# A change to a kernel

A Trainium2 kernel in raw Bass. Each change is traced through the code before it is run; then its result is given, and at the end why.

## The inputs

The reference program's inputs, by name, type and shape:

~~~text
x: float32 [8, 128, 512]
itok_B_2_6: int32 [8]
L0_cond_W_gate: float32 [1376, 512]
L0_cond_W_up: float32 [1376, 512]
L0_cond_W_down: float32 [512, 1376]
L0_cond_A_gate: float32 [1, 16, 16, 512]
L0_cond_B_gate: float32 [1, 16, 1376, 16]
L0_cond_A_up: float32 [1, 16, 16, 512]
L0_cond_B_up: float32 [1, 16, 1376, 16]
L0_cond_A_down: float32 [1, 16, 16, 1376]
L0_cond_B_down: float32 [1, 16, 512, 16]
L0_ffn_ln_w: float32 [512]
L0_ffn_gate_w: float32 [1792, 512]
L0_ffn_up_w: float32 [1792, 512]
L0_ffn_down_w: float32 [512, 1792]
~~~

## The kernel

This version passes the check below. Parts that the changes do not touch are left out, as marked.

~~~python
from contextlib import ExitStack
import concourse.bass as bass
from concourse import mybir
TOK, H, R, RANK, B = 1024, 512, 16, 16, 8
P = 128
KT = H // P
FC, FF = 11, 14
CH = 512
CR = 1376 - (FC - 1) * P
NC, NF = FC - 1, FF
G1, G2 = NC, NC + NF
S1, S2 = G1 - 2, G1 + NF - 4
KS = 96
# ... lines 14 to 20 stand in the diff
X11, X21, X22, XT1, XT2, XT3, XT4 = range(7)
# ... lines 22 to 32 stand in the diff
    ctx = ExitStack()
    with ctx:
        def sb(name, shape, dt, where=ctx):
            return where.enter_context(nc.sbuf_tensor(name, shape, dt))
        def sem(name):
            return ctx.enter_context(nc.semaphore(name))
        def v32(ap):
            return ap.bitcast(f32)
        ones = sb("ones", [P, P], f32r)
        mask = sb("mask", [P, CH], f32)
# ... lines 43 to 45 left out
        idx = sb("idx", [1, B], i32)
        xs = sb("xs", [P, 7, 2, 2, CH], f32r)
        wraw = sb("wraw", [P, 2, 4, 256], f32)
        wsum = sb("wsum", [P, 4, 256], f32)
        ws = sb("ws", [P, 2, 7, 2, 256], f32r)
        with ExitStack() as way:
            tadd = sb("tadd", [64, CH], f32, way)
            tsum = sb("tsum", [64, CH], f32, way)
            bdr = sb("bdr", [64, 2, H], f32, way)
        with ExitStack() as way:
            sb("skip_t", [P, 2, CH], f32, way)
# ... lines 57 to 62 stand in the diff
        wdr = sb("wdr", [P, 2, H], f32)
        with ExitStack() as way:
            raw0 = sb("bgu_raw0", [P, 4, CHUNK[0]], f32, way)
# ... lines 66 to 74 left out
        with ExitStack() as way:
            sb("skip_0c", [P, TOK], f32, way)
            xa0 = sb("xa0", [P, KT, CH], f32, way)
            xa1 = sb("xa1", [P, KT, CH], f32, way)
# ... lines 79 to 85 stand in the diff
            xsum_f = sb("xsum_f", [P, 4, 2, CH], f32, way)
            sb("skip_6", [P, 3, TOK], f32, way)
            nx1 = sb("nx1", [P, KT, CH], f32, way)
            nx0 = sb("nx0", [P, KT, CH], f32, way)
            sqr = sb("sqr", [P, 2, CH], f32, way)
        with ExitStack() as way:
            sb("skip_11", [P, 11, TOK], f32, way)
            ad_raw = sb("ad_raw", [P, B, FC * RANK], f32, way)
        act = sb("act", [P, FF, TOK], f32)
# ... lines 95 to 103 stand in the diff
        N_BANK = [bank[0], bank[3]]
        DA_BANK, DB_BANK, DG_BANK = [bank[3], bank[7]], [bank[0], bank[2]], [bank[5], bank[1]]
        xa, nx = [xa0, xa1], [nx0, nx1]
# ... lines 107 to 115 stand in the diff
        vraw = wdr[:, :, :].rearrange("p a n -> p (a n)").rearrange("p (c m) -> p c m", m=256)
        jraw = wraw[:, :, :, :].rearrange("p a b n -> p (a b) n")
# ... lines 118 to 122 left out
        def act_at(f, t):
            return act[:, f, t * CH:(t + 1) * CH]
# ... lines 125 to 145 left out
        def w_of(g):
            return g + 2 if g < S1 else g + 4
        def unit_act(n):
            i, t = UNITS[n]
# ... lines 150 to 159 stand in the diff
        s_ad_ld, s_bd_ld = sem("ad_loaded"), sem("bd_loaded")
# ... lines 161 to 169 stand in the diff
        s_wsum = sem("w_sums")
        s_wahi, s_wbhi, s_walo, s_wblo = sem("w_blocks_hi"), sem("w_sums_hi"), sem("w_blocks_lo"), sem("w_sums_lo")
        s_q1, s_g, s_p4, s_p6, s_q2, s_p3, s_p7, s_l22 = (sem(n) for n in (
            "q1_done", "g_done", "p4_done", "p6_done", "q2_done", "p3_done", "p7_done", "l22_done"))
        s_ca, s_cm, s_cu = sem("q1_copied"), sem("g_copied"), sem("u2_copied")
        s_c11, s_c21 = [sem("c11_silu"), sem("c11_act")], [sem("c21_silu"), sem("c21_act")]
        s_s12, s_s22 = sem("c12_silu"), sem("c22_silu")
        s_c12, s_b22, s_l22r = sem("c12_summed"), sem("c22_summed"), sem("c22_with_lora")
# ... lines 178 to 186 left out
        s_ug, s_uu, s_us, s_um = sem("unit_gate"), sem("unit_up"), sem("unit_silu"), sem("unit_act")
        s_z, s_pre, s_res = sem("last_product"), sem("residual_with_copy"), sem("residual_added")
        s_v_ld, s_vsum, s_vhi, s_vlo = sem("v_loaded"), sem("v_sums"), sem("v_hi"), sem("v_lo")
        s_j_ld, s_jhi, s_jlo = sem("j_loaded"), sem("j_hi"), sem("j_lo")
        s_dsum, s_dca, s_dcm, s_dcu = sem("down_sums"), sem("down_q1_copied"), sem("down_g_copied"), sem("down_u2_copied")
        XC = {n: i + 1 for i, n in enumerate(("a0", "a1", "b0", "b1", "12", "22", "t1", "t2", "t3", "t4"))}
        XF = {n: i + 1 for i, n in enumerate(("11", "21", "12", "22", "t1", "t2", "t3", "t4"))}
        T_SLOT = (XT1, XT2, XT3, XT4)
        block = ctx.enter_context(nc.Block())
# ... lines 196 to 205 stand in the diff
                    sp.wait_ge(s_tlo, 2)
                if n >= 2:
                    sp.wait_ge(s_wdlo, n - 1)
                sp.dma_start(wdr[:, n % 2, :], wd_in[n]).then_inc(s_wd_ld[n % 2], 16)
            def load_stack(c):
# ... lines 211 to 213 left out
                for b in range(B):
                    row = RANK * (b % 2)
                    sp.dma_start(raw[c % 2][row:row + RANK, b // 2, 0:CHUNK[c]],
                                 bgu_in[ds(which[b], 1), :, first:first + CHUNK[c]].rearrange("o r m -> (o r) m")
                                 ).then_inc(s_raw_ld[c % 2], 16)
# ... lines 219 to 235 stand in the diff
            load_w(3)
            sp.dma_start(lnw[:, :], lnw_in[:, :]).then_inc(s_lnw, 16)
            load_w(4)
# ... lines 239 to 245 stand in the diff
            load_w(6)
            load_stack(4)
# ... lines 248 to 265 left out
            def load_v(k):
                if k >= 1:
                    sp.wait_ge(s_vlo, k)
                sp.dma_start(vraw, vs_in[k].rearrange("p (a m) -> p a m", a=4)).then_inc(s_v_ld, 16)
            load_v(0)
            for g in range(S1, S2 - 2):
                load_w(w_of(g + 2))
                if g > S1 and (g - S1) % 2 == 0:
                    load_v((g - S1) // 2)
# ... lines 275 to 282 stand in the diff
                if j == 0:
                    sp.wait_ge(s_c22f, S2 // 2)
                    sp.wait_ge(s_c12f, S2 // 2)
                    for h in range(4):
                        sp.dma_start(xres[:, h, :], xT_in[1, :, h, :]).then_inc(s_xr_ld[h], 16)
# ... lines 288 to 300 left out
            for h in range(3):
                sp.wait_ge(s_out[h], 32)
# ... lines 303 to 311 stand in the diff
                                    pattern=[[-RANK, 4], [0, P]], channel_multiplier=1).then_inc(s_mask, 1)
# ... lines 313 to 318 stand in the diff
            nc.gpsimd.memset(v32(tneg[KS:P, :, :]), 0.0).then_inc(s_pad, 1)
            pool.wait_ge(s_p4, S1)
            for t in range(2):
                nc.gpsimd.memset(v32(bd[t][KS:P, :, :]), 0.0).then_inc(s_pad_d, 1)
                nc.gpsimd.memset(v32(td[t][KS:P, :]), 0.0).then_inc(s_pad_d, 1)
        @block.scalar
        def _(a):
# ... lines 326 to 336 stand in the diff
                w_free(j)
# ... lines 338 to 344 stand in the diff
                    a.wait_ge(s_wsum, 3 * g + 3)
                    copy(ws[:, j % 2, 3:7, 0, :], wsum[:, :, :]).then_inc(s_wbhi, 1)
            def ca(j):
# ... lines 348 to 355 stand in the diff
            def cm(j):
                a.wait_ge(s_g, j + 1)
# ... lines 358 to 361 left out
                copy(mu[:, j % 2, 0, :], G_BANK[j % 2][:, :]).then_inc(s_cm, 1)
# ... lines 363 to 369 left out
            def silu(out_ap, in_ap, scale=1.0):
                return nc.scalar.activation(out_ap, in_ap, ACT.Silu, scale=scale)
# ... lines 372 to 388 left out
            def stack_hi(c, t):
                if t == 0:
                    a.wait_ge(s_raw_ld[c % 2], 16 * B * (c // 2 + 1))
                    if c == 2:
                        a.wait_ge(s_uu, 4)
                    elif c >= 3:
                        a.wait_ge(s_p4, 2 * c - 4)
                part = (slice(2 * t, 2 * t + 2), slice(0, CHUNK[c]))
                copy(stk[c % 2][0:32, part[0], part[1]], raw[c % 2][0:32, part[0], part[1]]).then_inc(s_stkhi, 1)
                copy(stk[c % 2][64:KS, part[0], part[1]], raw[c % 2][0:32, part[0], part[1]]).then_inc(s_stkhi, 1)
            def unit_silu(n):
# ... lines 400 to 406 stand in the diff
                copy(flat[32:64, :], raw).then_inc(s_thi, 1)
            def t_neg():
                a.wait_ge(s_tlo, 1)
# ... lines 410 to 416 stand in the diff
                    a.wait_ge(s_stklo, 2 * len(CHUNK))
                elif n == 3:
                    a.wait_ge(s_p4, S1)
                copy(wdc[:, n, 0, :], wdr[:, n % 2, :]).then_inc(s_wdhi, 1)
            def hi_v(k):
                a.wait_ge(s_vsum, 4 * k + 4)
                copy(vs[:, k, :, 0, :], vraw).then_inc(s_vhi, 1)
            def hi_j(n):
# ... lines 425 to 430 left out
                copy(ws[:, j % 2, k, 0, :], jraw[:, k, :]).then_inc(s_jhi, 1)
            def act_c_ready(eng, u):
# ... lines 433 to 440 stand in the diff
                    eng.wait_ge((s_c21[1], s_c22f)[t], n // 2)
# ... lines 442 to 449 left out
            def hi_down(i):
# ... lines 451 to 463 left out
                copy(slot_f(i, 0), down_op(i)).then_inc(s_ahi, 1)
            def copy_q1():
                a.wait_ge(s_use, product_end(0))
                for i in range(2):
                    copy(DB_BANK[i][:, :], DA_BANK[i][:, :]).then_inc(s_dca, 1)
            def copy_g():
                a.wait_ge(s_use, product_end(1))
                a.wait_ge(s_wblo, G2)
                for i in range(2):
                    copy(dm5[:, i, :], DG_BANK[i][:, :]).then_inc(s_dcm, 1)
            def copy_u2():
                a.wait_ge(s_use, product_end(2))
                a.wait_ge(s_vlo, KF)
                for i in range(2):
                    copy(du2[:, i, :], DB_BANK[i][:, :]).then_inc(s_dcu, 1)
            def hi_ad():
                a.wait_ge(s_ad_ld, 16 * B)
# ... lines 481 to 492 left out
            def td_add(t):
                a.wait_ge(s_t, t + 1)
                for q in range(2):
                    half = slice(256 * q, 256 * q + 256)
# ... lines 497 to 507 left out
            def square(m):
# ... lines 509 to 516 left out
                to = third if (t, h) == (1, 2) else sqr[:, min(h, 1), :]
# ... lines 518 to 524 left out
            def rsqrt(t):
# ... lines 526 to 531 left out
                nc.scalar.activation(rt[:, 1, :], N_BANK[t][:, :], ACT.Abs_reciprocal_sqrt, bias=eps[:, 0:1], scale=1.0 / H
# ... lines 533 to 581 stand in the diff
            def group(j, last):
# ... lines 583 to 692 left out
            nc.scalar.dma_start(out[0, :, 3, 256:CH], xres_0(3)[:, 256:CH]).then_inc(s_out[3], 16)
        @block.vector
        def _(v):
            def sub(out_ap, raw, part):
# ... lines 697 to 706 stand in the diff
                v.wait_ge(s_wsum, 3 * g + 1)
                nc.vector.tensor_tensor(wsum[:, 2, :], wsum[:, 1, :], raw_w[:, 1, :], ALU.add).then_inc(s_wsum, 1)
# ... lines 709 to 719 stand in the diff
            def c12(j):
# ... lines 721 to 723 left out
                to = part if j % 2 == 0 else u2
                nc.vector.tensor_tensor(to, u2, G_BANK[j % 2][:, :], ALU.add).then_inc(s_c12, 1)
# ... lines 726 to 729 left out
            def c22_sum(j):
# ... lines 731 to 733 left out
                to = part if j % 2 == 0 else m5
# ... lines 735 to 759 left out
            def lo_x(ph, value, out_ap, raw, part):
                v.wait_ge(s_xhi[ph], value)
                sub(out_ap, raw, part).then_inc(s_xlo[ph], 1)
            def stack_lo(c, t):
                v.wait_ge(s_stkhi, 4 * c + 2 * t + 2)
                part = (slice(2 * t, 2 * t + 2), slice(0, CHUNK[c]))
                sub(stk[c % 2][32:64, part[0], part[1]], raw[c % 2][0:32, part[0], part[1]],
                    stk[c % 2][0:32, part[0], part[1]]).then_inc(s_stklo, 1)
            def unit_mul(n):
                v.wait_ge(s_us, n + 1)
# ... lines 770 to 790 stand in the diff
            def sums_v(k):
                v.wait_ge(s_v_ld, 16 * (k + 1))
                for q, (to, more) in enumerate(((3, 0), (0, 1), (1, 3), (2, 1))):
                    if q >= 1:
                        v.wait_ge(s_vsum, 4 * k + q)
                    nc.vector.tensor_tensor(vraw[:, to, :], vraw[:, to, :], vraw[:, more, :], ALU.add).then_inc(s_vsum, 1)
# ... lines 797 to 850 left out
            def td_sum(t):
# ... lines 852 to 855 left out
                for q in range(2):
                    rows, half = slice(32 * q, 32 * q + 32), slice(256 * q, 256 * q + 256)
                    nc.vector.tensor_tensor(tadd[rows, half], tadd[rows, half], T_BANK[t][rows, half], ALU.add
                                            ).then_inc(s_tsum, 1)
                for q in range(2):
                    rows, half = slice(32 * q, 32 * q + 32), slice(256 * q, 256 * q + 256)
# ... lines 862 to 868 left out
            def add_square(t, h):
# ... lines 870 to 876 left out
                more = third if (t, h) == (1, 2) else sqr[:, 1, :]
# ... lines 878 to 915 left out
            def x_sum(ph, i):
                x0, x1, s = (xa0, xa1, xsum_c) if ph == 0 else (nx0, nx1, xsum_f)
                if i == 0:
                    nc.vector.tensor_tensor(s[:, 0], x0[:, 0:2, :], x1[:, 0:2, :], ALU.subtract).then_inc(s_xsum[ph], 1)
                else:
                    v.wait_ge(s_xsum[ph], min(i, 2))
                    half = (x1[:, 2:4, :], x0[:, 0:2, :], x0[:, 2:4, :])[i - 1]
                    nc.vector.scalar_tensor_tensor(s[:, i], s[:, min(i - 1, 1)], -1.0, half, ALU.mult, ALU.subtract
                                                   ).then_inc(s_xsum[ph], 1)
            def lo_t(ph, i):
                lo_x(ph, (XC, XF)[ph][f"t{i + 1}"], xs[:, T_SLOT[i], 1], (xsum_c, xsum_f)[ph][:, i], xs[:, T_SLOT[i], 0])
# ... lines 927 to 980 stand in the diff
                    c22_sum(j - 1)
# ... lines 982 to 1129 left out
        def _(pe):
            mm = nc.tensor.matmul
            def product(z, j, w, c, start):
                for k in range(2):
                    for s, r in PASSES:
                        ins = mm(z[:, :], ws[:, j % 2, w, s, k * P:(k + 1) * P], xs[:, c, r, k, :],
                                 start=(start and k == 0 and s == 0 and r == 0), stop=(k == 1 and s == 1),
                                 skip_group_check=True)
                return ins
            def lora(z, c, cols, g, t, neg=False, alone=False):
                t_op = tneg[:, g, :] if neg else tgu[:, t, g, :]
                m = cols.stop - cols.start
                for q in range(2):
                    half = slice(256 * q, 256 * q + 256)
                    ins = mm(z[0:m, half], stk[c % 2][:, 2 * t + q, cols], t_op[:, half],
                             start=(alone and q == 0), stop=(q == 1), skip_group_check=True)
                return ins
            def group_lora(z, j, i, t, neg=False, alone=False):
# ... lines 1148 to 1168 stand in the diff
            def p4(j):
                pe.wait_ge(s_b22, j + 1)
                if j in (0, S1):
                    pe.wait_ge(s_xlo[j // S1], (XC, XF)[j // S1]["t4"])
# ... lines 1173 to 1191 left out
            def group_loras(j):
                pe.wait_ge(s_stklo, 2 * (1 + j // 2) + 2)
                group_lora(A_BANK[j % 2], j, 0, 0).then_inc(s_q2, 1)
                group_lora(G_BANK[j % 2], j, 0, 1).then_inc(s_p3, 1)
                if j >= 1:
# ... lines 1197 to 1203 stand in the diff
                if j in (0, S1):
                    pe.wait_ge(s_xlo[j // S1], (XC, XF)[j // S1]["t3"])
                product(B_BANK[j % 2], j, WS3, XT3, False).then_inc(s_p7, 1)
# ... lines 1207 to 1217 left out
            def x_op(k, t, part):
                return xs[:, ((X11, X12), (X21, X22))[k // 2][t], part, k % 2, :]
            def conv(z, j, i, t, ks=range(KT)):
                for k in ks:
                    if k == 2 and (j, i, t) == (G1, 0, 1):
                        pe.wait_ge(s_xlo[1], XF["22"])
                    w = ((W11, W12), (W21, W22))[i][k // 2]
                    for s, r in PASSES:
                        ins = mm(z[:, :], ws[:, j % 2, w, s, (k % 2) * P:(k % 2) * P + P], x_op(k, t, r),
                                 start=(k == 0 and s == 0 and r == 0), stop=(k == KT - 1 and s == 1), skip_group_check=True)
                return ins
            def unit_lora(n, g):
                i, t = UNITS[n]
                first = 256 + 256 * g + P * i
                return lora(UNIT_BANK[n][g], 0, slice(first, first + P), g, t)
            pe.wait_ge(s_warm, 1)
# ... lines 1234 to 1291 stand in the diff
                for s, r in PASSES:
                    ins = mm(z[:, :], wd[:, s, h * P:(h + 1) * P], x[r],
# ... lines 1294 to 1306 left out
            def lora_c(t, h):
                for q in range(2):
                    half = slice(256 * q, 256 * q + 256)
# ... lines 1310 to 1388 left out
            close(1)
# ... lines 1390 to 1397 stand in the diff
            sum_squares(1, 0)
            sum_squares(1, 1)
            conv(UNIT_BANK[4][0], G1, 0, 0, range(3, KT)).then_inc(s_ug, 1)
            conv(UNIT_BANK[4][1], G1 + 1, 0, 0).then_inc(s_uu, 1)
            pe.wait_ge(s_tsum, 4)
            conv(UNIT_BANK[5][0], G1, 1, 0).then_inc(s_ug, 1)
# ... lines 1404 to 1412 left out
            def down_item(i, tiles=range(2)):
                p, k = i // KF, i % KF
                for h in tiles:
                    for s, r in PASSES:
                        ins = mm(DOWN[p][3][h][:, :], down_w(i, s)[:, h * P:(h + 1) * P], slot_f(i, r),
                                 start=(p < 2 and k == 0 and s == 0 and r == 0), stop=(k == KF - 1 and s == 1),
                                 skip_group_check=True)
# ... lines 1420 to 1452 left out
def kernel(**inputs):
# ... lines 1454 to 1464 left out
    def groups(gate, up, apart):
        return np.stack([pairs(gate, apart), pairs(up, apart)], 1).reshape(2 * apart, P, 4 * 256)
    seq_b = [(0, 10), (1, 10)] + [(g, p + 5 * i) for p in range(5) for g in range(2) for i in range(2)]
    x = arr("x").reshape(TOK, H)
    wg, wu = arr("L0_cond_W_gate"), arr("L0_cond_W_up")
    short = np.stack([wg[NC * P:], wu[NC * P:]])
# ... lines 1471 to 1478 left out
    feeds = {
# ... lines 1480 to 1486 stand in the diff
        "vj_in": np.stack([blocks[b].transpose(1, 0, 2) for b in ((0, 0), (0, 1), (1, 1))]).reshape(3, P, KF * 256),
        "agu_in": a_gu.reshape(2, R, RANK, KT, P).transpose(1, 4, 0, 3, 2).reshape(R, P, 2 * KT * RANK),
# ... lines 1489 to 1501 left out
~~~

## The check

Each version is built for the chip and then run in the instruction-level simulator with its race detector on. The run must end, and the outputs must be finite and agree with the reference within bounds. A version can fail by a data race, a semaphore race, a deadlock, NaN or inf, wrong values, a read of memory that it has not written, or a refusal by the build. The simulator fills memory that was never written with NaN and refuses most reads of bytes that still belong to an earlier tile.

## Change 1, to the kernel above

~~~diff
--- before.py
+++ after.py
@@ -14,7 +14,7 @@
 CHUNK = (768, 512, 512, 512, 512)
 NORM_EPS = 1e-5
 LORA_SCALE = 0.5
-WARM = 8
+WARM = 10
 ORDER_C = [0, 5, 1, 6, 2, 7, 3, 8, 4, 9, 10]
 KF = FF // 2
 J_AT = (0, 3, 5)
@@ -22,11 +22,11 @@
 X12 = XT4
 W11, W12, W22, WS3, WS1, WS2, WS4 = range(7)
 W21 = WS3
-UNITS = ((0, 0), (0, 1), (1, 0), (1, 1), (0, 0), (1, 0), (0, 1), (1, 1))
+UNITS = ((0, 0), (1, 0), (0, 1), (1, 1)) * 2
 PASSES = ((0, 0), (0, 1), (1, 0))
 RING_C = (XT1, XT2, X22, XT3, XT4)
 RING_F = (X11, XT1, XT2, X21, X22, XT3, XT4)
-def build(nc, xT_in, idx_in, wsh_in, wgu_in, wd_in, vs_in, vj_in, agu_in, bgu_in, ad_in, bd_in, lnw_in, out):
+def build(nc, xT_in, idx_in, wsh_in, w0_in, wgu_in, wd_in, vs_in, vj_in, agu_in, bgu_in, ad_in, bd_in, lnw_in, out):
     f32, f32r, i32 = mybir.dt.float32, mybir.dt.float32r, mybir.dt.int32
     ALU, ACT = mybir.AluOpType, mybir.ActivationFunctionType
     ds = bass.ds
@@ -57,6 +57,8 @@
             rt = sb("rt", [P, 2, CH], f32, way)
         with ExitStack() as way:
             xres = sb("xres", [P, 4, CH], f32, way)
+        with ExitStack() as way:
+            wsh_lo = sb("short_w_lo", [P, KT * 2 * 2 * P], f32r, way)
         mu = sb("mu", [P, 2, 2, CH], f32)
         with ExitStack() as way:
             traw = sb("traw", [64, 4, 256], f32, way)
@@ -79,7 +81,8 @@
             sb("skip_5", [P, TOK], f32, way)
             xsum_c = sb("xsum_c", [P, 4, 2, CH], f32, way)
             sb("skip_10", [P, TOK], f32, way)
-            ag = sb("ag", [P, 2, 2, KT, P], f32r, way)
+            w0_3 = sb("first_w_3", [P, 2, 4 * P], f32r, way)
+            sb("skip_12c", [P, TOK], f32, way)
             agu_raw = sb("agu_raw", [P, B, 2, KT, RANK], f32, way)
         with ExitStack() as way:
             sb("skip_0", [P, 2, TOK], f32, way)
@@ -95,9 +98,8 @@
         bank = [ctx.enter_context(nc.psum_tensor(f"bank{i}", [P, CH], f32)) for i in range(8)]
         A_BANK, B_BANK, G_BANK = [bank[0], bank[1]], [bank[2], bank[4]], [bank[5], bank[6]]
         L_BANK = bank[7]
-        SHORT_BANK = [[bank[5], bank[6]], [bank[7], bank[4]]]
-        TA_BANK = [bank[3], bank[1]]
-        UNIT_BANK = [(bank[0], bank[2]), (bank[3], bank[1]), (bank[5], bank[6]), (bank[7], bank[4]),
+        SHORT_BANK = [[bank[0], bank[5]], [bank[3], bank[1]]]
+        UNIT_BANK = [(bank[3], bank[1]), (bank[6], bank[4]), (bank[2], bank[7]), (bank[6], bank[4]),
                      (bank[0], bank[2]), (bank[1], bank[4]), (bank[5], bank[7]), (bank[6], bank[3])]
         Y_BANK = [[bank[0], bank[1], bank[2], bank[3]], [bank[4], bank[5], bank[6], bank[7]]]
         T_BANK = [bank[7], bank[1]]
@@ -107,9 +109,19 @@
         raw, stk = [raw0, raw1], [stk0, stk1]
         wsh_raw = xsum_c[:, 0, :, :].rearrange("p a b -> p (a b)")[:, 0:2 * KT * CR].rearrange(
             "p (k g m) -> p k g m", g=2, k=KT)
-        wsh = xs[:, XT1, :, :, :].rearrange("p s k n -> p (s k n)").rearrange(
-            "p (s k g m) -> p s k g m", s=2, g=2, k=KT)
-        wsh_pad = xs[:, XT1, :, :, :].rearrange("p s k n -> p (s k n)").rearrange("p (x m) -> p x m", m=P)[:, :, CR:P]
+        w0_flat = ws[:, 1, :, :, :].rearrange("p c s m -> p (c s m)")[:, 0:6 * 4 * P].rearrange("p (k s x) -> p k s x", k=3, s=2)
+        w0_raw = wraw[:, :, :, :].rearrange("p a b n -> p (a b n)").rearrange("p (k x) -> p k x", k=KT)
+        wsh = [part.rearrange("p (k g q m) -> p k g q m", k=KT, g=2, q=2)
+               for part in (xs[:, XT3, :, :, :].rearrange("p s k n -> p (s k n)"), wsh_lo[:, :])]
+        wsh_w = [part.rearrange("p k g q m -> p (k g) q m")[:, :, :, 0:CR] for part in wsh]
+        raw_kg = wsh_raw.rearrange("p k g m -> p (k g) m").unsqueeze(2).to_broadcast([P, 2 * KT, 2, CR])
+        def w0(s, k):
+            return w0_flat[:, k, s, :] if k < 3 else w0_3[:, s, :]
+        def w0_tile(s, k, g, i):
+            return w0(s, k)[:, (2 * g + i) * P:(2 * g + i + 1) * P]
+        def lora_a(s, b):
+            at = CR + RANK * (b % 2)
+            return wsh[s][:, :, :, b % 4 // 2, at:at + RANK].rearrange("p k g r -> p g k r")
         ws_flat = [ws[:, t, :, :, :].rearrange("p c s m -> p (c s m)") for t in range(2)]
         bd = [flat[:, 4 * CH:6 * CH].rearrange("p (q n) -> p q n", q=2) for flat in ws_flat]
         td = [flat[:, 6 * CH:7 * CH] for flat in ws_flat]
@@ -150,10 +162,10 @@
             return act_at((0, 5, 0, 7)[i + 2 * (n // 4)], t)
         s_idx, s_lnw, s_lnws, s_mask, s_warm = sem("idx_loaded"), sem("lnw_loaded"), sem("lnw_scaled"), sem("mask_made"), sem("warm_made")
         s_maskr = sem("mask_repeated")
-        s_wsh_pad, s_pad, s_pad_d = sem("short_w_padding_zero"), sem("padding_zero"), sem("down_lora_padding_zero")
+        s_act_pad, s_pad, s_pad_d = sem("short_act_padding_zero"), sem("padding_zero"), sem("down_lora_padding_zero")
         s_table = sem("table_touched")
         s_x0_ld, s_x1_ld = [sem(f"x_half_0_loaded_{k}") for k in range(3)], [sem(f"x_half_1_loaded_{k}") for k in range(2)]
-        s_wsh_ld, s_agu_ld = [sem("short_w_loaded_0"), sem("short_w_loaded_1")], sem("agu_loaded")
+        s_w0_ld, s_wsh_ld, s_agu_ld = [sem(f"first_w_loaded_{k}") for k in range(KT)], sem("short_w_loaded"), sem("agu_loaded")
         s_w_ld = [sem("w_loaded_even"), sem("w_loaded_odd")]
         s_raw_ld = [sem("bgu_loaded_0"), sem("bgu_loaded_1")]
         s_wd_ld = [sem("wd_loaded_even"), sem("wd_loaded_odd")]
@@ -161,9 +173,10 @@
         s_xr_ld = [sem(f"xres_loaded_{i}") for i in range(4)]
         s_x0r_ld = [sem(f"xres_0_loaded_{i}") for i in range(4)]
         s_out = [sem(f"out_stored_{i}") for i in range(4)]
-        s_wsh_hi0, s_wsh_hi, s_wsh_lo, s_short = sem("short_w_hi_0"), sem("short_w_hi"), sem("short_w_lo"), sem("short_projected")
+        s_w0hi0, s_w0hi, s_w0lo = sem("first_w_hi_0"), sem("first_w_hi"), sem("first_w_lo")
+        s_wsh_hi, s_wsh_lo, s_short = sem("short_w_hi"), sem("short_w_lo"), sem("short_projected")
         s_xhi, s_xlo, s_xsum = ([sem(f"x_{w}_{ph}") for ph in "cf"] for w in ("hi", "lo", "sum"))
-        s_agu_hi, s_agu_lo, s_ta = sem("agu_hi"), sem("agu_lo"), sem("t_projected")
+        s_agu_hi, s_agu_lo = sem("agu_hi"), sem("agu_lo")
         s_stkhi, s_stklo = sem("stack_hi"), sem("stack_lo")
         s_tm, s_thi, s_tlo, s_tneg = sem("t_masked"), sem("t_hi"), sem("t_lo"), sem("t_negated")
         s_shl, s_shs, s_shm = sem("short_with_lora"), sem("short_silu"), sem("short_act")
@@ -196,10 +209,12 @@
         @block.sync
         def _(sp):
             def load_w(j):
-                if j >= 2:
-                    sp.wait_ge(s_walo, j - 1)
-                    sp.wait_ge(s_wblo, j - 1)
-                sp.dma_start(wraw[:, j % 2, :, :], wgu_in[j].rearrange("p (a m) -> p a m", a=4)
+                if j < 4:
+                    sp.wait_ge(s_w0lo, (2, 4)[j - 2])
+                else:
+                    sp.wait_ge(s_walo, j - 3)
+                    sp.wait_ge(s_wblo, j - 3)
+                sp.dma_start(wraw[:, j % 2, :, :], wgu_in[j - 2].rearrange("p (a m) -> p a m", a=4)
                              ).then_inc(s_w_ld[j % 2], 16)
             def load_wd(n):
                 if n == 0:
@@ -219,17 +234,14 @@
             sp.dma_start(xa0[:, 0, :], xT_in[0, :, 0, :]).then_inc(s_x0_ld[0], 16)
             sp.dma_start(xa0[:, 1, :], xT_in[0, :, 1, :]).then_inc(s_x0_ld[1], 16)
             sp.dma_start(xa0[:, 2:4, :], xT_in[0, :, 2:4, :]).then_inc(s_x0_ld[2], 16)
-            sp.dma_start(idx[:, :], idx_in[:, :]).then_inc(s_idx, 16)
-            for k in range(2):
-                sp.dma_start(xa1[:, 2 * k:2 * k + 2, :], xT_in[1, :, 2 * k:2 * k + 2, :]).then_inc(s_x1_ld[k], 16)
-            load_w(0)
-            load_w(1)
             sp.wait_ge(s_idx, 16)
             which = []
             for b in range(B):
                 which.append(sp.value_load(idx[0:1, b:b + 1], min_val=0, max_val=R - 1))
                 sp.dma_start(agu_raw[:, b], agu_in[ds(which[b], 1)].rearrange(
                     "o p (g k r) -> (o p) g k r", g=2, k=KT)).then_inc(s_agu_ld, 16)
+            for k in range(2):
+                sp.dma_start(xa1[:, 2 * k:2 * k + 2, :], xT_in[1, :, 2 * k:2 * k + 2, :]).then_inc(s_x1_ld[k], 16)
             load_stack(0)
             load_w(2)
             load_stack(1)
@@ -239,7 +251,8 @@
             load_stack(2)
             load_w(5)
             load_stack(3)
-            sp.wait_ge(s_ta, 2)
+            sp.wait_ge(s_agu_lo, B)
+            sp.wait_ge(s_uu, 4)
             for b in range(B):
                 sp.dma_start(ad_raw[:, b, :], ad_in[ds(which[b], 1)].rearrange("o p f -> (o p) f")
                              ).then_inc(s_ad_ld, 16)
@@ -275,8 +288,8 @@
             load_v(KF - 2)
             for j in range(3):
                 if j == 0:
-                    sp.wait_ge(s_walo, G2)
-                    sp.wait_ge(s_wblo, G2)
+                    sp.wait_ge(s_walo, G2 - 2)
+                    sp.wait_ge(s_wblo, G2 - 2)
                 else:
                     sp.wait_ge(s_jlo, KF * j)
                 sp.dma_start(jraw[:, 0:KF, :], vj_in[j].rearrange("p (k m) -> p k m", k=KF)).then_inc(s_j_ld, 16)
@@ -303,9 +316,7 @@
             sp.wait_ge(s_out[3], 48)
         @block.gpsimd
         def _(pool):
-            nc.gpsimd.memset(v32(wsh_pad), 0.0).then_inc(s_wsh_pad, 1)
             m = mask[0:64, :].rearrange("p (b n) -> p b n", b=4)
-            pool.wait_ge(s_wsh_pad, 1)
             nc.gpsimd.memset(mask[0:64, :], LORA_SCALE).then_inc(s_mask, 1)
             pool.wait_ge(s_mask, 1)
             nc.gpsimd.affine_select(out=m, in_=m, compare_op=ALU.is_ge, fill=0.0, base=0,
@@ -313,6 +324,8 @@
             pool.wait_ge(s_mask, 2)
             nc.gpsimd.affine_select(out=m, in_=m, compare_op=ALU.is_ge, fill=0.0, base=RANK - 1,
                                     pattern=[[RANK, 4], [0, P]], channel_multiplier=-1).then_inc(s_mask, 1)
+            pool.wait_ge(s_w0hi0, 1)
+            nc.gpsimd.memset(act[CR:P, FC - 1, :], 0.0).then_inc(s_act_pad, 1)
             nc.gpsimd.memset(v32(tgu[KS:P, :, :, :]), 0.0).then_inc(s_pad, 1)
             nc.gpsimd.memset(v32(stk0[KS:P, :, :]), 0.0).then_inc(s_pad, 1)
             nc.gpsimd.memset(v32(stk1[KS:P, :, :]), 0.0).then_inc(s_pad, 1)
@@ -326,11 +339,11 @@
             def copy(out_ap, in_ap, scale=1.0):
                 return nc.scalar.activation(out_ap, in_ap, ACT.Copy, scale=scale)
             def w_free(j):
-                a.wait_ge(s_w_ld[j % 2], 16 * (j // 2 + 1))
-                if j in (2, G1 + 2):
-                    a.wait_ge(s_ug, 4 if j < G1 else 8)
+                a.wait_ge(s_w_ld[j % 2], 16 * (j // 2))
+                if j == G1 + 2:
+                    a.wait_ge(s_ug, 8)
                 elif j in (3, G1 + 3):
-                    a.wait_ge(s_uu, 4 if j < G1 else 8)
+                    a.wait_ge(s_uu, 4 if j == 3 else 8)
                 elif j >= 4:
                     a.wait_ge(s_p4, j - 3 if j < G1 + 4 else j - 5)
             def hi_a(j):
@@ -338,7 +351,7 @@
                 copy(ws[:, j % 2, 0:3, 0, :], wraw[:, j % 2, 1:4, :]).then_inc(s_wahi, 1)
             def hi_b(j):
                 w_free(j)
-                if j in (0, 1, G1, G1 + 1):
+                if j in (G1, G1 + 1):
                     copy(ws[:, j % 2, W21, 0, :], wraw[:, j % 2, 0, :]).then_inc(s_wbhi, 1)
                 else:
                     g = j - 2 if j < G1 else j - 4
@@ -348,8 +361,10 @@
                 a.wait_ge(s_q1, j + 1)
                 if j >= 2:
                     a.wait_ge(s_c21[j % 2], j // 2)
-                if j in (0, S1):
-                    a.wait_ge(s_um, 1 if j == 0 else 5)
+                if j == 0:
+                    a.wait_ge(s_us, 3)
+                elif j == S1:
+                    a.wait_ge(s_um, 5)
                 elif j in (1, S1 + 1):
                     a.wait_ge(s_um, 4 if j == 1 else 6)
                 copy(B_BANK[j % 2][:, :], A_BANK[j % 2][:, :]).then_inc(s_ca, 1)
@@ -400,7 +415,7 @@
                 a.wait_ge(s_ug, n + 1)
                 silu(unit_act(n), UNIT_BANK[n][0][:, :]).then_inc(s_us, 1)
             def t_hi(t):
-                a.wait_ge(s_tm, 4 * t + 4)
+                a.wait_ge(s_tm, 2 * t + 2)
                 flat = tgu[:, t, :, :].rearrange("p g n -> p (g n)")
                 raw = traw[32 * t:32 * t + 32, :, :].rearrange("p a n -> p (a n)")
                 copy(flat[0:32, :], raw).then_inc(s_thi, 1)
@@ -410,7 +425,7 @@
                 copy(tneg[0:KS, :, :], v32(tgu[0:KS, 0, :, :]), -1.0).then_inc(s_tneg, 1)
             def short_silu(t):
                 a.wait_ge(s_shl, t + 1)
-                silu(act_at(10, t), SHORT_BANK[t][0][:, :]).then_inc(s_shs, 1)
+                silu(act_at(10, t)[0:CR, :], SHORT_BANK[t][0][0:CR, :]).then_inc(s_shs, 1)
             def hi_wd(n):
                 a.wait_ge(s_wd_ld[n % 2], 16 * (n // 2 + 1))
                 if n == 0:
@@ -433,8 +448,9 @@
                 t, n = u // 11, u % 11
                 if n == 10:
                     eng.wait_ge(s_shm, t + 1)
+                    eng.wait_ge(s_act_pad, 1)
                 elif n < 2:
-                    eng.wait_ge(s_um, 1 + t + 2 * n)
+                    eng.wait_ge(s_um, 1 + 2 * t + n)
                 elif n % 2 == 0:
                     eng.wait_ge((s_c11[1], s_c12f)[t], n // 2)
                 else:
@@ -533,49 +549,59 @@
                                      ).then_inc(s_rs, 1)
             def hi_x(ph, c, raw):
                 copy(xs[:, c, 0, :, :], raw).then_inc(s_xhi[ph], 1)
-            nc.scalar.dma_start(wsh_raw[:, 0], wsh_in[:, 0]).then_inc(s_wsh_ld[0], 16)
+            def load_w0(k):
+                nc.scalar.dma_start(w0_raw[:, k], w0_in[k]).then_inc(s_w0_ld[k], 16)
+            def hi_agu(b):
+                copy(lora_a(0, b), agu_raw[:, b]).then_inc(s_agu_hi, 1)
+            load_w0(0)
+            nc.scalar.dma_start(idx[:, :], idx_in[:, :]).then_inc(s_idx, 16)
             a.wait_ge(s_warm, 2)
             silu(stat[:, 1:2], stat[:, 0:1]).then_inc(s_table, 1)
-            nc.scalar.dma_start(wsh_raw[:, 1:KT], wsh_in[:, 1:KT]).then_inc(s_wsh_ld[1], 16)
+            for k in range(1, KT):
+                load_w0(k)
+            nc.scalar.dma_start(wsh_raw, wsh_in).then_inc(s_wsh_ld, 16)
             for k in range(KT):
+                if k >= 1:
+                    a.wait_ge(s_w0_ld[k], 16)
+                    copy(w0(0, k), w0_raw[:, k]).then_inc(s_w0hi, 1)
                 if k < 3:
                     a.wait_ge(s_x0_ld[k], 16)
                 copy(xs[:, (X11, X21)[k // 2], 0, k % 2, :], xa0[:, k, :]).then_inc(s_xhi[0], 1)
-                if k == 0:
-                    a.wait_ge(s_wsh_ld[1], 16)
-                    copy(wsh[:, 0, 1:KT, :, 0:CR], wsh_raw[:, 1:KT]).then_inc(s_wsh_hi, 1)
+            a.wait_ge(s_wsh_ld, 16)
+            for q in range(2):
+                copy(wsh_w[0][:, :, q, :], raw_kg[:, :, q, :]).then_inc(s_wsh_hi, 1)
+            a.wait_ge(s_agu_ld, 16 * B)
+            for b in range(4):
+                hi_agu(b)
             a.wait_ge(s_x1_ld[0], 16)
             hi_x(0, X12, xa1[:, 0:2, :])
             a.wait_ge(s_x1_ld[1], 16)
             hi_x(0, X22, xa1[:, 2:4, :])
-            hi_a(0)
-            hi_b(0)
-            a.wait_ge(s_agu_ld, 16 * B)
-            for b in range(B):
-                to = ag[:, b // 4, 0, :, :].rearrange("p k (g b r) -> p g k b r", g=2, b=4)
-                copy(to[:, :, :, b % 4, :], agu_raw[:, b]).then_inc(s_agu_hi, 1)
-            hi_a(1)
-            hi_b(1)
             stack_hi(0, 0)
+            a.wait_ge(s_xsum[0], 1)
+            hi_x(0, T_SLOT[0], xsum_c[:, 0])
+            a.wait_ge(s_short, 1)
+            for b in range(4, B):
+                hi_agu(b)
             t_hi(0)
-            stack_hi(0, 1)
-            t_hi(1)
-            a.wait_ge(s_short, 2)
-            for i in range(3):
-                a.wait_ge(s_xsum[0], i + 1)
-                hi_x(0, T_SLOT[i], xsum_c[:, i])
-                if i == 1:
-                    short_silu(0)
-                    short_silu(1)
+            a.wait_ge(s_xsum[0], 2)
+            hi_x(0, T_SLOT[1], xsum_c[:, 1])
             unit_silu(0)
             unit_silu(1)
+            short_silu(0)
+            stack_hi(0, 1)
+            hi_a(2)
             t_neg()
+            hi_b(2)
+            t_hi(1)
             stack_hi(1, 0)
+            a.wait_ge(s_short, 2)
+            a.wait_ge(s_xsum[0], 3)
+            hi_x(0, T_SLOT[2], xsum_c[:, 2])
             unit_silu(2)
+            unit_silu(3)
+            short_silu(1)
             stack_hi(1, 1)
-            unit_silu(3)
-            hi_a(2)
-            hi_b(2)
             a.wait_ge(s_xsum[0], 4)
             a.wait_ge(s_uu, 4)
             hi_x(0, XT4, xsum_c[:, 3])
@@ -697,10 +723,10 @@
                 return nc.vector.tensor_tensor(out_ap, raw, v32(part), ALU.subtract)
             def sums(j):
                 g = j - 2 if j < G1 else j - 4
-                v.wait_ge(s_w_ld[j % 2], 16 * (j // 2 + 1))
+                v.wait_ge(s_w_ld[j % 2], 16 * (j // 2))
                 if g >= 1:
-                    v.wait_ge(s_wbhi, w_of(g - 1) + 1)
-                    v.wait_ge(s_wblo, w_of(g - 1) + 1)
+                    v.wait_ge(s_wbhi, w_of(g - 1) - 1)
+                    v.wait_ge(s_wblo, w_of(g - 1) - 1)
                 raw_w = wraw[:, j % 2, :, :]
                 nc.vector.tensor_tensor(wsum[:, 0:2, :], raw_w[:, 1::2, :], raw_w[:, 0:1, :].to_broadcast([P, 2, 256]),
                                         ALU.add).then_inc(s_wsum, 1)
@@ -709,11 +735,11 @@
                 v.wait_ge(s_wsum, 3 * g + 2)
                 nc.vector.tensor_tensor(wsum[:, 3, :], wsum[:, 2, :], raw_w[:, 2, :], ALU.add).then_inc(s_wsum, 1)
             def lo_a(j):
-                v.wait_ge(s_wahi, j + 1)
+                v.wait_ge(s_wahi, j - 1)
                 sub(ws[:, j % 2, 0:3, 1, :], wraw[:, j % 2, 1:4, :], ws[:, j % 2, 0:3, 0, :]).then_inc(s_walo, 1)
             def lo_b(j):
-                v.wait_ge(s_wbhi, j + 1)
-                if j in (0, 1, G1, G1 + 1):
+                v.wait_ge(s_wbhi, j - 1)
+                if j in (G1, G1 + 1):
                     sub(ws[:, j % 2, W21, 1, :], wraw[:, j % 2, 0, :], ws[:, j % 2, W21, 0, :]).then_inc(s_wblo, 1)
                 else:
                     sub(ws[:, j % 2, 3:7, 1, :], wsum[:, :, :], ws[:, j % 2, 3:7, 0, :]).then_inc(s_wblo, 1)
@@ -770,21 +796,21 @@
                 v.wait_ge(s_uu, n + 1)
                 nc.vector.tensor_tensor(unit_act(n), unit_act(n), UNIT_BANK[n][1][:, :], ALU.mult).then_inc(s_um, 1)
             def t_mask(t):
-                v.wait_ge(s_ta, t + 1)
+                v.wait_ge(s_short, t + 1)
+                more = mask[96:P, 256:CH].unsqueeze(1).to_broadcast([32, 2, 256])
                 for g in range(2):
-                    for q in range(2):
-                        rows, cols = slice(64 * g + 32 * q, 64 * g + 32 * q + 32), slice(256 * q, 256 * q + 256)
-                        nc.vector.tensor_tensor(traw[32 * t:32 * t + 32, 2 * g + q, :], TA_BANK[t][rows, cols], mask[rows, cols], ALU.mult
-                                                ).then_inc(s_tm, 1)
+                    nc.vector.tensor_tensor(traw[32 * t:32 * t + 32, 2 * g:2 * g + 2, :],
+                                            SHORT_BANK[t][g][96:P, :].rearrange("p (q n) -> p q n", q=2), more, ALU.mult
+                                            ).then_inc(s_tm, 1)
             def t_lo(t):
                 v.wait_ge(s_thi, 2 * t + 2)
-                v.wait_ge(s_tm, 4 * t + 4)
+                v.wait_ge(s_tm, 2 * t + 2)
                 flat = tgu[:, t, :, :].rearrange("p g n -> p (g n)")
                 sub(flat[64:KS, :], traw[32 * t:32 * t + 32, :, :].rearrange("p a n -> p (a n)"), flat[32 * t:32 * t + 32, :]).then_inc(s_tlo, 1)
             def short_act(t):
                 v.wait_ge(s_shs, t + 1)
-                part = act_at(10, t)
-                nc.vector.tensor_tensor(part, part, SHORT_BANK[t][1][:, :], ALU.mult).then_inc(s_shm, 1)
+                part = act_at(10, t)[0:CR, :]
+                nc.vector.tensor_tensor(part, part, SHORT_BANK[t][1][0:CR, :], ALU.mult).then_inc(s_shm, 1)
             def lo_wd(n):
                 v.wait_ge(s_wdhi, n + 1)
                 sub(wdc[:, n, 1, :], wdr[:, n % 2, :], wdc[:, n, 0, :]).then_inc(s_wdlo, 1)
@@ -927,54 +953,56 @@
             nc.vector.memset(v32(ones[:, :]), 1.0).then_inc(s_warm, 1)
             nc.vector.memset(stat[:, :], 0.0).then_inc(s_warm, 1)
             nc.vector.memset(eps[:, :], NORM_EPS).then_inc(s_warm, 1)
-            v.wait_ge(s_wsh_ld[0], 16)
-            nc.vector.tensor_copy(wsh[:, 0, 0, :, 0:CR], wsh_raw[:, 0]).then_inc(s_wsh_hi0, 1)
-            v.wait_ge(s_wsh_hi0, 1)
-            sub(wsh[:, 1, 0, :, 0:CR], wsh_raw[:, 0], wsh[:, 0, 0, :, 0:CR]).then_inc(s_wsh_lo, 1)
+            def lo_agu(b):
+                v.wait_ge(s_agu_hi, b + 1)
+                sub(lora_a(1, b), agu_raw[:, b], lora_a(0, b)).then_inc(s_agu_lo, 1)
+            v.wait_ge(s_w0_ld[0], 16)
+            nc.vector.tensor_copy(w0(0, 0), w0_raw[:, 0]).then_inc(s_w0hi0, 1)
             for k in range(KT):
+                if k == 0:
+                    v.wait_ge(s_w0hi0, 1)
+                else:
+                    v.wait_ge(s_w0hi, k)
+                sub(w0(1, k), w0_raw[:, k], w0(0, k)).then_inc(s_w0lo, 1)
                 c = (X11, X21)[k // 2]
                 lo_x(0, k + 1, xs[:, c, 1, k % 2, :], xa0[:, k, :], xs[:, c, 0, k % 2, :])
-                if k == 0:
-                    v.wait_ge(s_wsh_hi, 1)
-                    sub(wsh[:, 1, 1:KT, :, 0:CR], wsh_raw[:, 1:KT], wsh[:, 0, 1:KT, :, 0:CR]).then_inc(s_wsh_lo, 1)
+            for q in range(2):
+                v.wait_ge(s_wsh_hi, q + 1)
+                sub(wsh_w[1][:, :, q, :], raw_kg[:, :, q, :], wsh_w[0][:, :, q, :]).then_inc(s_wsh_lo, 1)
+            for b in range(4):
+                lo_agu(b)
             lo_x(0, XC["12"], xs[:, X12, 1], xa1[:, 0:2, :], xs[:, X12, 0])
+            v.wait_ge(s_mask, 3)
+            nc.vector.tensor_copy(mask[96:P, 256:CH], mask[32:64, 256:CH]).then_inc(s_maskr, 1)
             lo_x(0, XC["22"], xs[:, X22, 1], xa1[:, 2:4, :], xs[:, X22, 0])
-            lo_a(0)
-            lo_b(0)
-            v.wait_ge(s_mask, 3)
-            nc.vector.tensor_copy(mask[64:P, :], mask[0:64, :]).then_inc(s_maskr, 1)
-            for b in range(B):
-                v.wait_ge(s_agu_hi, b + 1)
-                hl = [ag[:, b // 4, s, :, :].rearrange("p k (g b r) -> p g k b r", g=2, b=4)[:, :, :, b % 4, :] for s in range(2)]
-                sub(hl[1], agu_raw[:, b], hl[0]).then_inc(s_agu_lo, 1)
-            lo_a(1)
-            lo_b(1)
             v.wait_ge(s_wsh_lo, 2)
             x_sum(0, 0)
+            stack_lo(0, 0)
+            x_sum(0, 1)
             v.wait_ge(s_maskr, 1)
             t_mask(0)
-            x_sum(0, 1)
-            t_mask(1)
+            for b in range(4, B):
+                lo_agu(b)
+            lo_t(0, 0)
             t_lo(0)
-            stack_lo(0, 0)
-            stack_lo(0, 1)
-            t_lo(1)
-            lo_t(0, 0)
-            x_sum(0, 2)
             lo_t(0, 1)
-            short_act(0)
-            short_act(1)
-            lo_t(0, 2)
-            x_sum(0, 3)
             unit_mul(0)
             unit_mul(1)
+            short_act(0)
             sums(2)
+            x_sum(0, 2)
+            stack_lo(0, 1)
+            lo_a(2)
+            t_mask(1)
+            lo_b(2)
+            t_lo(1)
+            lo_t(0, 2)
             stack_lo(1, 0)
-            stack_lo(1, 1)
-            lo_a(2)
-            lo_b(2)
             unit_mul(2)
             unit_mul(3)
+            short_act(1)
+            stack_lo(1, 1)
+            x_sum(0, 3)
             lo_t(0, 3)
             def group(j, first, last):
                 if j > first:
@@ -1148,21 +1176,25 @@
                 first = 256 * (j % 2) + P * i
                 return lora(z, 1 + j // 2, slice(first, first + P), j % 2, t, neg, alone)
             def q1(j):
-                pe.wait_ge(s_walo, w_of(j) + 1)
+                pe.wait_ge(s_walo, w_of(j) - 1)
                 if j >= 2:
                     pe.wait_ge(s_c11[j % 2], j // 2)
-                if j in (0, S1):
-                    pe.wait_ge(s_us, 1 if j == 0 else 5)
-                elif j in (1, S1 + 1):
-                    pe.wait_ge(s_um, 2 if j == 1 else 6)
+                if j == 0:
+                    pe.wait_ge(s_shs, 1)
+                elif j == 1:
+                    pe.wait_ge(s_shm, 2)
+                elif j == S1:
+                    pe.wait_ge(s_us, 5)
+                elif j == S1 + 1:
+                    pe.wait_ge(s_um, 6)
                 product(A_BANK[j % 2], j, W11, X11, True).then_inc(s_q1, 1)
             def g_prod(j):
-                pe.wait_ge(s_wblo, w_of(j) + 1)
+                pe.wait_ge(s_wblo, w_of(j) - 1)
                 if j in (0, S1):
                     pe.wait_ge(s_xlo[j // S1], (XC, XF)[j // S1]["t1"])
-                    pe.wait_ge(s_us, 3 if j == 0 else 7)
+                    pe.wait_ge(*((s_shm, 1) if j == 0 else (s_us, 7)))
                 elif j in (1, S1 + 1):
-                    pe.wait_ge(*((s_um, 3) if j == 1 else (s_us, 8)))
+                    pe.wait_ge(s_us, 4 if j == 1 else 8)
                 if j >= 2:
                     pe.wait_ge(s_c12, j - 1)
                 product(G_BANK[j % 2], j, WS1, XT1, True).then_inc(s_g, 1)
@@ -1197,7 +1229,7 @@
                     pe.wait_ge(s_l22r, j)
                 else:
                     pe.wait_ge(s_tneg, 1)
-                    pe.wait_ge(s_us, 4)
+                    pe.wait_ge(s_um, 3)
                 group_lora(L_BANK, j, 1, 1, alone=True).then_inc(s_l22, 1)
             def p7(j):
                 pe.wait_ge(s_cu, j + 1)
@@ -1234,58 +1266,65 @@
             for i in range(WARM):
                 mm(B_BANK[i % 2][:, :].rearrange("p (k n) -> p k n", k=KT), ones[:, :],
                    ones[:, :].unsqueeze(1).to_broadcast([P, KT, P]), start=True, stop=True)
-            pe.wait_ge(s_wsh_pad, 1)
-            for t in range(2):
+            def first_units():
                 for k in range(KT):
-                    if t == 0:
-                        pe.wait_ge(s_xhi[0], k + 1)
-                        if k < 2:
-                            pe.wait_ge(s_wsh_lo, k + 1)
-                    elif k % 2 == 0:
-                        pe.wait_ge(s_xhi[0], XC["12"] + k // 2)
+                    if k == 0:
+                        pe.wait_ge(s_w0hi0, 1)
+                    else:
+                        pe.wait_ge(s_w0hi, k)
+                    pe.wait_ge(s_xhi[0], k + 1)
                     for s, r in ((0, 0), (1, 0), (0, 1)):
+                        if s == 1:
+                            pe.wait_ge(s_w0lo, k + 1)
                         if r == 1:
-                            if t == 0:
-                                pe.wait_ge(s_xlo[0], k + 1)
-                            elif k % 2 == 0:
-                                pe.wait_ge(s_xlo[0], XC["12"] + k // 2)
-                        for g in range(2):
-                            ins = mm(SHORT_BANK[t][g][:, :], wsh[:, s, k, g, :], x_op(k, t, r),
-                                     start=(k == 0 and s == 0 and r == 0), stop=(k == KT - 1 and r == 1), skip_group_check=True)
-                ins.then_inc(s_short, 1)
-            for t in range(2):
-                pe.wait_ge(s_agu_lo, B)
+                            pe.wait_ge(s_xlo[0], k + 1)
+                        for i in range(2):
+                            for g in range(2):
+                                mm(UNIT_BANK[i][g][:, :], w0_tile(s, k, g, i), x_op(k, 0, r),
+                                   start=(k == 0 and s == 0 and r == 0), stop=(k == KT - 1 and r == 1), skip_group_check=True)
+            def conv_0(n, g):
+                for k in range(KT):
+                    if k % 2 == 0:
+                        pe.wait_ge(s_xlo[0], XC["12"] + k // 2)
+                    for s, r in PASSES:
+                        mm(UNIT_BANK[n][g][:, :], w0_tile(s, k, g, UNITS[n][0]), x_op(k, 1, r),
+                           start=(k == 0 and s == 0 and r == 0), stop=(k == KT - 1 and s == 1), skip_group_check=True)
+            def short(t):
                 for k in range(KT):
                     for s, r in PASSES:
-                        ins = mm(TA_BANK[t][:, :], ag[:, t, s, k, :], x_op(k, t, r),
-                                 start=(k == 0 and s == 0 and r == 0), stop=(k == KT - 1 and s == 1))
-                ins.then_inc(s_ta, 1)
-            pe.wait_ge(s_walo, 1)
-            conv(UNIT_BANK[0][0], 0, 0, 0)
-            pe.wait_ge(s_walo, 2)
-            conv(UNIT_BANK[0][1], 1, 0, 0)
-            pe.wait_ge(s_tm, 8)
-            conv(UNIT_BANK[1][0], 0, 0, 1)
-            conv(UNIT_BANK[1][1], 1, 0, 1)
-            pe.wait_ge(s_pad, 4)
-            for t in range(2):
+                        for g in range(2):
+                            for q in range(2):
+                                half = slice(256 * q, 256 * q + 256)
+                                ins = mm(SHORT_BANK[t][g][:, half], wsh[s][:, k, g, q, :], x_op(k, t, r)[:, half],
+                                         start=(k == 0 and s == 0 and r == 0 and q == 0), stop=(k == KT - 1 and s == 1 and q == 1),
+                                         skip_group_check=True)
+                ins.then_inc(s_short, 1)
+            def first_loras(t):
                 pe.wait_ge(s_tlo, t + 1)
                 pe.wait_ge(s_stklo, t + 1)
+                for n in range(2 * t, 2 * t + 2):
+                    unit_lora(n, 0).then_inc(s_ug, 1)
+                    unit_lora(n, 1).then_inc(s_uu, 1)
                 for g in range(2):
                     ins = lora(SHORT_BANK[t][g], 0, slice(g * P, g * P + P), g, t)
                 ins.then_inc(s_shl, 1)
-            for n in range(2):
-                unit_lora(n, 0).then_inc(s_ug, 1)
-                unit_lora(n, 1).then_inc(s_uu, 1)
-            pe.wait_ge(s_wblo, 2)
-            for n in range(2, 4):
-                pe.wait_ge(s_shs, n - 1)
-                conv(UNIT_BANK[n][0], 0, 1, n - 2)
-                unit_lora(n, 0).then_inc(s_ug, 1)
-            for n in range(2, 4):
-                pe.wait_ge(s_shm, n - 1)
-                conv(UNIT_BANK[n][1], 1, 1, n - 2)
-                unit_lora(n, 1).then_inc(s_uu, 1)
+            first_units()
+            pe.wait_ge(s_wsh_lo, 2)
+            pe.wait_ge(s_agu_lo, 4)
+            short(0)
+            conv_0(2, 0)
+            conv_0(2, 1)
+            pe.wait_ge(s_pad, 4)
+            first_loras(0)
+            pe.wait_ge(s_us, 1)
+            pe.wait_ge(s_um, 1)
+            pe.wait_ge(s_agu_lo, B)
+            short(1)
+            pe.wait_ge(s_us, 2)
+            pe.wait_ge(s_um, 2)
+            conv_0(3, 0)
+            conv_0(3, 1)
+            first_loras(1)
             for j in range(S1):
                 group(j, 0)
             def down(z, wd, x, h, start):
@@ -1390,8 +1429,8 @@
             close(2)
             rest(3)
             close(3)
-            pe.wait_ge(s_walo, G1 + 2)
-            pe.wait_ge(s_wblo, G1 + 2)
+            pe.wait_ge(s_walo, G1)
+            pe.wait_ge(s_wblo, G1)
             pe.wait_ge(s_xlo[1], XF["21"])
             pe.wait_ge(s_var, 1)
             conv(UNIT_BANK[4][0], G1, 0, 0, range(3))
@@ -1480,7 +1519,9 @@
         "xT_in": x.T.reshape(KT, P, 2, CH).transpose(2, 1, 0, 3),
         "idx_in": arr("itok_B_2_6").reshape(1, B),
         "wsh_in": short.reshape(2, CR, KT, P).transpose(3, 2, 0, 1),
-        "wgu_in": np.concatenate([groups(wg[:NC * P], wu[:NC * P], NC // 2),
+        "w0_in": np.stack([[w[f * P:f * P + P] for f in (0, NC // 2)] for w in (wg, wu)]).reshape(
+            2, 2, P, KT, P).transpose(3, 4, 0, 1, 2).reshape(KT, P, 4 * P),
+        "wgu_in": np.concatenate([groups(wg[:NC * P], wu[:NC * P], NC // 2)[2:],
                                   groups(arr("L0_ffn_gate_w"), arr("L0_ffn_up_w"), NF // 2)], 0),
         "wd_in": wd_c,
         "vs_in": np.stack([blocks[b] for b in ((1, 0), (0, 0), (0, 1), (1, 1))], 2).reshape(KF, P, 4 * 256),
~~~

### Trace

1. Hunks in order.
- WARM goes from 8 to 10. UNITS is reordered to (0,0),(1,0),(0,1),(1,1) for both phases. `build` gains `w0_in`.
- `wsh_lo` is a new overlay at the address of `mu`. `ag` is replaced by `w0_3` plus a skip.
- SHORT_BANK becomes [[0,5],[3,1]]. UNIT_BANK 0..3 become (3,1),(6,4),(2,7),(6,4).
- New views: `w0_flat` in ws[:,1], `w0_raw` in wraw, `wsh` in XT3 and `wsh_lo`, and `lora_a`.
- Semaphores: s_w0_ld, s_w0hi0, s_w0hi, s_w0lo and s_act_pad arrive; s_ta, s_wsh_pad and s_wsh_hi0 go.
- SP: the load order changes, `load_w(0)` and `load_w(1)` go, and the counts in `load_w`, the ad load and the j load change.
- Pool: the wsh_pad memset goes and an act_pad memset comes.
- ACT: `w_free`, `hi_b`, `ca`, `t_hi`, `short_silu`, `act_c_ready` and the prologue change.
- DVE: `sums`, `lo_a`, `lo_b`, `t_mask`, `t_lo`, `short_act` and the prologue change.
- PE: `q1`, `g_prod`, the L_BANK wait, the prologue and the waits before unit 4 change.
- Host: `w0_in` is added and `wgu_in` loses its first two blocks.

2. Space and overlays. CR = 1376 - 1280 = 96. In blocks of TOK floats over `act`, the first overlay is skip 0, xa0 1-2, xa1 3-4, skip 5, xsum_c 6-9, skip 10, w0_3 (2*512 = 1024) 11, skip 12, agu_raw 13. The total is unchanged. `ad_raw` has 1408 floats from block 11, so it covers w0_3. The ad load waits `sp.wait_ge(s_uu, 4)`, which follows `conv_0(3, 1)`, the last reader of w0_3. This overlay is ordered.

3. Does `wsh_lo` (2048 floats) collide with `mu` (2*2*512 = 2048 floats)? `cm(0)` writes mu after `a.wait_ge(s_g, j + 1)`. PE issues `g_prod(0)` after `short(1)`, the last reader of wsh_lo, and the Trainium skill's TensorE page says matmuls complete in program order. That write closes; the other mu writers stand in omitted lines.

4. First weights. `w0_flat` takes 3072 of the 3584 floats of ws[:,1]. The first overwrite is hi_a(3), where `w_free(3)` waits s_uu >= 4. w0_raw k = 0,1 lies in wraw[:,0] and k = 2,3 in wraw[:,1]. `load_w` waits s_w0lo 2 for j = 2 and 4 for j = 3, and each w0lo follows the matching hi copy. The host shape (k, p, g, i, m) agrees with `(2 * g + i) * P`.

5. Short weights and LoRA A. `wsh_w` and `raw_kg[:, :, q, :]` are both [P, 8, 96]. `lora_a` fills columns 96..127, with half b % 4 // 2. Blocks 4..7 reuse the columns of 0..3, and ACT waits `s_short, 1` before rewriting them, with lo_agu behind agu_hi. `short(1)` waits s_agu_lo 8. XT3 is rewritten only after `s_short, 2`. wsh_raw lies in xsum_c[:,0], and DVE waits s_wsh_lo 2 before `x_sum(0, 0)`.

6. Mask. Rows 32:64 of columns 256:512 hold blocks 2 and 3, which is the two-block diagonal that rows 96:128 need for either half. Pool finishes at s_mask 3, and DVE waits that and then s_maskr before `t_mask(0)`. The latter reads one PSUM and one SBUF operand, both from partition 96, which is legal.

7. PSUM bits. `short` sets start only at q == 0 for each bank. By the skill's PSUM page that clears the whole bank over the written quadrants, so the q == 1 matmul overwrites where its bits are clear. Later passes add. B_BANK seeds copied by `ca` find bits set, since units 2 and 3 wrote banks 2 and 4 over all 512 columns. No wrong sum appears here.

8. Bank reuse. short(1) on 3,1 waits s_us 1 and s_um 1. Unit 3 on 6,4 waits 2 and 2. q1(0) on bank 0 waits s_shs 1; q1(1) on bank 1 waits s_shm 2; g_prod(0) on 5 waits s_shm 1; g_prod(1) on 6 waits s_us 4. L_BANK 7 waits s_um 3. `ca(0)` to bank 2 waits s_us 3, and `ca(1)` to bank 4 waits s_um 4. All are covered.

9. Padding. Silu and product write act rows 0:96 of block 10. Pool zeroes 96:128, and `act_c_ready` waits s_act_pad. No NaN enters there.

10. Can the prologue stall? DVE reaches t_mask(0) after wsh_lo 2, agu_lo 4, xsum 2 and stklo 1, and PE's short(0) needs only the first two. ACT then passes short 1, does agu_hi 8 and t_hi(0) at s_tm 2. t_lo(0) gives tlo 1, first_loras(0) gives ug and uu 2, and the silus and unit_muls give us and um 2. short(1) and conv_0(3) follow. DVE's stack_lo(0,1) gives stklo 2. t_mask(1), t_hi(1) at s_tm 4 and t_lo(1) give tlo 2, and first_loras(1) gives uu 4. hi_b(2) and lo_b(2) do not depend on unit 3. hi_x of XT3, then XT4 after xsum 4, end the prologue. It drains.

11. Rebased counts. Weight blocks now run j = 2..23, since `load_w(0)`, `hi_a(0)`, `lo_b(0)` and their j = 1 twins are removed. The highest block is w_of(S2 - 1) = w_of(19) = 19 + 4 = 23. Formerly s_wblo ended at 24; now lo_b(j) takes it to j - 1, so it ends at 22. The users changed to fit: `load_w` j - 3, `q1` and `g_prod` w_of(j) - 1, `sums` w_of(g-1) - 1, the j load G2 - 2 = 22, and unit 4 G1 = 10. Loads per parity are 16 * (j // 2), giving 16 for j = 2 and 80 for j = 10, which is right.

12. Is any user of s_walo or s_wblo left at the old count? `copy_g`, printed and in no hunk, still has `a.wait_ge(s_wblo, G2)`, with G2 = NC + NF = 10 + 14 = 24. The only printed increments of s_wblo are the two arms of `lo_b`, one per block.

13. Could s_wblo still reach 24? That would need lo_b(24) and lo_b(25), waiting s_wbhi 23 and 24. hi_b for those needs `w_free`, which waits s_w_ld[0] at 16 * 12 = 192 for j = 24. Even loads 2..22 make 11, or 176. The last printed `load_w(w_of(g + 2))` at g = S2 - 3 = 17 is block 23, and the host array now has 8 + 14 = 22 blocks, indices 0..21. The j blocks increment s_jlo instead. So 24 is out of reach.

14. Is `copy_g` run? Its call stands in omitted lines. It is the printed producer of s_dcm, "down_g_copied", for the second product of the last down projection, whose first and third copies are its siblings. When ACT comes to it, it waits for ever. The final store of h = 3 is issued by ACT at the end of its block, so `sp.wait_ge(s_out[3], 48)` is never met either.

15. Weighing. Steps 2 to 10 leave no race, bank conflict, unwritten read or illegal operand in the printed lines. The missed rebase in `copy_g` is certain on every schedule: a wait for 24 on a semaphore that ends at 22. The forecast is a hang late in the run, in the down projection.

Verdict before the run: it deadlocks (chance of passing: 3 in 100).

### Result

The version deadlocked.

~~~text
DeadlockException: Deadlock detected!
simulate(): machine quiescent with 19 timeline(s) still parked — deadlock:
  core 0 I-1408: parked on SemWait { wait: SyncWait { sync_type: semaphore, id: 168, ant_name: Some("w_sums_lo"), wait_mode: sem_ge_imm, wait_value: Some(24), wait_reg: None }, receive_overhead_ns: 8 }
  core 0 I-2574: parked on SemWait { wait: SyncWait { sync_type: semaphore, id: 197, ant_name: Some("act_hi"), wait_mode: sem_ge_imm, wait_value: Some(44), wait_reg: None }, receive_overhead_ns: 7 }
[cut]
~~~

## Trying a fix

Steps 12 and 13 found it: id 168, `w_sums_lo`, is `s_wblo`, and wait_value 24 is `G2` in `copy_g`, while `lo_b` ends at 22. The parked `act_hi` wait for 44 is likely downstream; the message is cut there. The repair must supply `G2 - 2`.

~~~diff
--- before.py
+++ after.py
@@ -485,5 +485,5 @@
             def copy_g():
                 a.wait_ge(s_use, product_end(1))
-                a.wait_ge(s_wblo, G2)
+                a.wait_ge(s_wblo, G2 - 2)
                 for i in range(2):
                     copy(dm5[:, i, :], DG_BANK[i][:, :]).then_inc(s_dcm, 1)
~~~

The blocks run from 2 to 23, so `lo_b` raises `s_wblo` to exactly 22 and `copy_g` still waits for the last one, as before the change. No ordering is weakened. The other printed waits on this count are already rebased. The risk is an old count in a left-out line, or wrong values that the hang hid; the run had already passed the prologue and most of the down projection. Chance of passing: 88 in 100.

The patched version passed the check.

The run confirms that 22 is reachable and that, with it, the check finds no race, stall or wrong value in this version; it was not run on a chip. The patch cures the fault: it adds no order and gives up no overlap and no part of the change. The forecast's "most of the down projection" is a guess at left-out lines; the parked wait shows only that `copy_g` had got past `product_end(1)`. The printed lines show no other stale count.

## Why change 1 failed

A `wait_ge` for more than the final count of a semaphore that is only incremented never ends. That follows from the code's count of its increments. Before the change, the `lo_b` calls for the first two blocks made `G2` the exact final count, so the wait in `copy_g` stood for the last weight block's low part. A chip would stall too (not run): the code offers no further increment, and the Trainium skill's hang page names an unsatisfiable semaphore wait as a usual cause of a hang.

The trace in hindsight. The trace's forecast was right, and steps 12 and 13 decided it. Step 14 rested on a left-out line, since the call of `copy_g` is not printed; the parked wait shows that it is reached. The failing run got past the prologue, which bears out step 10. The patched version differs from the failing one in this wait alone, so its pass supports, for the simulator, the reuse and padding of steps 2 to 9. The trace named no second fault, and none showed.

To carry over. When a change adds or removes increments of a counting semaphore, list every wait on that semaphore, also in functions that no hunk touches. Recount for each wait the event that it stands for: a constant above the final count hangs, and one that has become too low lets its reader go early.
